# A change to a kernel

A Trainium2 kernel in Tile for eight cores. Each change is traced through the code before it is run; then its result is given, and at the end why.

## The inputs

From the reference program:

~~~python
kernel_name = 'mk_xattn_ffn_d1_seqx_r4_3b9cda'
~~~

The reference program's inputs, by name, type and shape, before any split over the cores:

~~~text
x: bfloat16 [8, 256, 512]
ctx_2048: bfloat16 [8, 256, 512]
mask_Bx1x2048_fk1: bfloat16 [8, 1, 512]
L0_xattn_Wq: bfloat16 [256, 256]
L0_xattn_bq: bfloat16 [256]
L0_xattn_Wk: bfloat16 [256, 256]
L0_xattn_bk: bfloat16 [256]
L0_xattn_Wv: bfloat16 [256, 256]
L0_xattn_bv: bfloat16 [256]
L0_ffn_router_w: bfloat16 [8, 512]
L0_ffn_shared_gate: bfloat16 [352, 512]
L0_ffn_shared_up: bfloat16 [352, 512]
L0_ffn_shared_down: bfloat16 [512, 352]
L0_ffn_w_gate: bfloat16 [8, 352, 512]
L0_ffn_w_up: bfloat16 [8, 352, 512]
L0_ffn_w_down: bfloat16 [8, 512, 352]
~~~

## The kernel

This version passes the check below.

~~~python
from contextlib import ExitStack
import concourse.bass as bass
import concourse.tile as tile
from concourse import mybir
from concourse.kernels.custom_comms.mesh import tile_mesh_allgather_device
AF = mybir.ActivationFunctionType
ALU = mybir.AluOpType
F32 = mybir.dt.float32
BF = mybir.dt.bfloat16
ENG = mybir.EngineType
P = 128
C = 256
T = 512
H = 16
D = 16
E = 8
I = 352
CH = (0, 128, 224)
KC = (P, 96, P)
CAP = 64
def input_shard_spec():
    ax = ("core_a", "core_b", "hbm")
    return {
        "x": (ax, None, None),
        "ctx_2048": (ax, None, None),
        "mask_Bx1x2048_fk1": (ax, None, None),
    }
def kernel(tc, ins, outs):
    nc = tc.nc
    x = ins["x"][0]
    ctx = ins["ctx_2048"][0]
    mask = ins["mask_Bx1x2048_fk1"][0]
    out = outs[0]
    with ExitStack() as st:
        cst = st.enter_context(tc.sbuf_pool(name="cst", bufs=1))
        wp = st.enter_context(tc.sbuf_pool(name="wp", bufs=1))
        act = st.enter_context(tc.sbuf_pool(name="act", bufs=1))
        wk = st.enter_context(tc.sbuf_pool(name="wk", bufs=2))
        pw = st.enter_context(tc.sbuf_pool(name="pw", bufs=3))
        ps_s = st.enter_context(tc.psum_pool(name="ps_s", bufs=5))
        ps_o = st.enter_context(tc.psum_pool(name="ps_o", bufs=1))
        ps_m = st.enter_context(tc.psum_pool(name="ps_m", bufs=2))
        x_sb = act.tile([P, 2, T], BF, name="x_sb")
        c_sb = act.tile([P, 2, T], BF, name="c_sb")
        rows = cst.tile([1, 3 * C + T], BF, name="rows")
        par = cst.tile([1, 2, P], BF, name="par")
        colf = cst.tile([P, 10], F32, name="colf")
        bqp = cst.tile([P, 1], F32, name="bqp")
        ones = cst.tile([P, P], BF, name="ones")
        rw_sb = cst.tile([E, T], BF, name="rw_sb")
        mhalf = cst.tile([P, 2], F32, name="mhalf")
        wT = {n: wp.tile([P, 2, C], BF, name="wT" + n) for n in "kqv"}
        qp = act.tile([P, 4, T], BF, name="qp")
        kp = act.tile([P, 2, T], BF, name="kp")
        va = act.tile([P, 4, H, 17], BF, name="va")
        qin = act.tile([P, 2, T], BF, name="qin")
        xin = act.tile([P, 4, 2, P], BF, name="xin")
        rw9 = cst.tile([P, 4, 9], BF, name="rw9")
        nsrw = cst.tile([P, E], F32, name="nsrw")
        warm = cst.tile([P, T], BF, name="warm")
        bvr = rows[:, 2 * C:3 * C]
        mrow = rows[:, 3 * C:3 * C + T]
        mTf = colf[:, 4:8]
        on2 = act.tile([P, 2, 4, 2, P], BF, name="on2")
        res = act.tile([P, 2, T], F32, name="res")
        osb = act.tile([P, 2, T], BF, name="osb")
        every = [act.tile([P, 8, T], BF, name=f"every{i}") for i in range(2)]
        wg = [wp.tile([P, 4, 2 * I], BF, name=f"wg{p}") for p in range(4)] + [wp.tile([P, 4, I], BF, name="wg4")]
        wu = [wp.tile([P, 4, 2 * I], BF, name=f"wu{p}") for p in range(4)] + [wp.tile([P, 4, I], BF, name="wu4")]
        wd = [wp.tile([P, 3, 2 * T], BF, name=f"wd{p}") for p in range(4)] + [wp.tile([P, 3, T], BF, name="wd4")]
        def load_w(p):
            if p == 4:
                sg, su, sd = ins["L0_ffn_shared_gate"], ins["L0_ffn_shared_up"], ins["L0_ffn_shared_down"]
            else:
                sg, su = (ins[n][2 * p:2 * p + 2].rearrange("e i h -> (e i) h") for n in ("L0_ffn_w_gate", "L0_ffn_w_up"))
                sd = ins["L0_ffn_w_down"][2 * p:2 * p + 2].rearrange("e h i -> (e h) i")
            nc.sync.dma_start_transpose(out=wg[p][:], in_=sg[:, :])
            nc.sync.dma_start_transpose(out=wu[p][:], in_=su[:, :])
            nc.sync.dma_start_transpose(out=wd[p][:, 0:2, :], in_=sd[:, 0:256])
            nc.sync.dma_start_transpose(out=wd[p][:, 2:3, :], in_=sd[:, 224:352])
        st.enter_context(tc.manual_schedule(engines={ENG.PE, ENG.Pool, ENG.SP}))
        nc.sync.dma_start(out=x_sb[:], in_=x.rearrange("(k p) t -> p k t", p=P))
        nc.scalar.dma_start(out=c_sb[:], in_=ctx.rearrange("(k p) t -> p k t", p=P))
        for n in "kqv":
            nc.sync.dma_start_transpose(out=wT[n][:], in_=ins["L0_xattn_W" + n][:, :])
        nc.scalar.dma_start(out=rw_sb[:], in_=ins["L0_ffn_router_w"][:, :])
        for p in (4, 0, 1, 2, 3):
            load_w(p)
        ident = cst.tile([P, P], BF, name="ident")
        triu = cst.tile([P, P], BF, name="triu")
        iot = cst.tile([P, E, CAP], BF, name="iot")
        nc.vector.memset(warm[:], 0.0)
        nc.vector.memset(ones[:], 1.0)
        nc.vector.memset(mhalf[:], -0.5)
        nc.vector.memset(rw9[:, :, 8:9], 1.0 / T)
        nc.vector.memset(par[:], 0.0)
        for q in range(2):
            nc.vector.memset(par[:, q, :].rearrange("p (j q d) -> p j q d", q=2, d=D)[:, :, q, :], 1.0)
        nc.gpsimd.dma_start(out=rows[:, 0:C], in_=ins["L0_xattn_bk"].rearrange("(o c) -> o c", o=1))
        nc.gpsimd.dma_start(out=rows[:, C:2 * C], in_=ins["L0_xattn_bq"].rearrange("(o c) -> o c", o=1))
        nc.gpsimd.dma_start(out=mrow, in_=mask[:, :])
        nc.gpsimd.dma_start(out=bvr, in_=ins["L0_xattn_bv"].rearrange("(o c) -> o c", o=1))
        nc.gpsimd.memset(ident[:], 1.0)
        nc.gpsimd.affine_select(out=ident[:], in_=ident[:], pattern=[[-1, P]], base=0,
                                channel_multiplier=1, compare_op=ALU.is_equal, fill=0.0)
        s6 = wk.tile([P, 2, 6], F32, name="s6a")
        mva = wk.tile([P, 2, 2], F32, name="mva")
        rsa = wk.tile([P, 2], F32, name="rsa")
        for k in range(2):
            nc.vector.bn_stats(out=s6[:, k, :], in_=x_sb[:, k, :])
        for k in range(2):
            nc.vector.bn_aggr(out=mva[:, k, :], in_=s6[:, k, :])
        nc.vector.tensor_scalar(out=rsa[:].unsqueeze(2), in0=mva[:, :, 1:2], scalar1=1e-5, scalar2=None, op0=ALU.add)
        nc.gpsimd.tensor_tensor(out=rsa[:], in0=rsa[:], in1=mhalf[:], op=ALU.pow)
        for k in range(2):
            nc.vector.tensor_scalar(out=qin[:, k, :], in0=x_sb[:, k, :], scalar1=mva[:, k, 0:1], scalar2=rsa[:, k:k + 1],
                                    op0=ALU.subtract, op1=ALU.mult)
        nc.gpsimd.memset(triu[:], 1.0)
        nc.gpsimd.affine_select(out=triu[:], in_=triu[:], pattern=[[1, P]], base=0,
                                channel_multiplier=-1, compare_op=ALU.is_ge, fill=0.0)
        nc.gpsimd.iota(iot[:], pattern=[[0, E], [1, CAP]], base=1, channel_multiplier=0,
                       allow_small_or_imprecise_dtypes=True)
        tail = [0, 0]
        def mt(shape, dt):
            if not tail[0]:
                return ps_m.tile(shape, dt, name="m")
            tail[1] += 1
            return ps_s.tile(shape, dt, name="s") if tail[1] % 7 < 5 else ps_m.tile(shape, dt, name="m")
        def evac(dst, src, n):
            if tail[0] and n % 2 == 0:
                nc.scalar.copy(out=dst, in_=src)
            else:
                nc.vector.tensor_copy(dst, src)
        def dummy(n, w=T):
            pt = ps_m.tile([P, T], F32, name="m")
            for _ in range(n):
                nc.tensor.matmul(pt[:, 0:w], lhsT=warm[:, 0:P], rhs=warm[:, 0:w], start=True, stop=True)
        def cols():
            pt = ps_m.tile([P, T], F32, name="m")
            srcs = [rows[:, n * P:(n + 1) * P] for n in range(4)] + [mrow[:, n * P:(n + 1) * P] for n in range(4)] + [par[:, q, :] for q in range(2)]
            for n, r in enumerate(srcs):
                nc.tensor.matmul(pt[:, n:n + 1], lhsT=r, rhs=ones[0:1, 0:1], start=True, stop=True)
            nc.vector.tensor_copy(colf[:], pt[:, 0:10])
            nc.vector.tensor_tensor(out=bqp[:], in0=colf[:, 2:3], in1=colf[:, 8:9], op=ALU.mult)
        def xtrans():
            pt = ps_m.tile([P, 4, 2, P], BF, name="m")
            for m in range(2):
                for t4 in range(4):
                    nc.tensor.transpose(pt[:, t4, m, :], x_sb[:, m, t4 * P:(t4 + 1) * P], ident[:])
            nc.scalar.copy(out=xin[:], in_=pt[:])
        def proj(n, src, f):
            pt = ps_m.tile([P, T], F32, name="m")
            for k in range(2):
                nc.tensor.matmul(pt[:], lhsT=wT[n][:, k, f * P:(f + 1) * P], rhs=src[:, k, :], start=(k == 0), stop=(k == 1))
            return pt
        def projk(f):
            pt = proj("k", c_sb, f)
            nc.vector.tensor_scalar(out=kp[:, f, :], in0=pt[:], scalar1=colf[:, f:f + 1], scalar2=None, op0=ALU.add)
        def projq(f):
            pt = proj("q", qin, f)
            for q in range(2):
                if f == 0 and q == 0:
                    nc.scalar.activation(out=qp[:, 0, :], in_=pt[:], func=AF.Identity, scale=colf[:, 8:9], bias=bqp[:])
                else:
                    nc.vector.tensor_scalar(out=qp[:, 2 * f + q, :], in0=pt[:], scalar1=colf[:, 2 + f:3 + f],
                                            scalar2=colf[:, 8 + q:9 + q], op0=ALU.add, op1=ALU.mult)
        def vproj(sc):
            pt = ps_m.tile([P, T], F32, name="m")
            for k in range(2):
                nc.tensor.matmul(pt[:, 0:C], lhsT=c_sb[:, k, sc * P:(sc + 1) * P], rhs=wT["v"][:, k, :],
                                 start=(k == 0), stop=False)
            nc.tensor.matmul(pt[:, 0:C], lhsT=ones[0:1, :], rhs=bvr, start=False, stop=True)
            nc.vector.tensor_scalar(out=va[:, sc, :, 0:16], in0=pt[:, 0:C].rearrange("p (h d) -> p h d", d=D),
                                    scalar1=mTf[:, sc:sc + 1], scalar2=None, op0=ALU.mult)
            nc.vector.tensor_copy(va[:, sc, :, 16:17], mTf[:, sc:sc + 1].unsqueeze(2).to_broadcast([P, H, 1]))
        def rwprep():
            rps = ps_m.tile([P, 4, E], BF, name="m")
            for k in range(4):
                nc.tensor.transpose(rps[:, k, :], rw_sb[:, k * P:(k + 1) * P], ident[0:E, 0:E])
            nc.vector.tensor_copy(rw9[:, :, 0:E], rps[:])
        def rwsum():
            pt = ps_m.tile([P, T], F32, name="m")
            for k in range(4):
                nc.tensor.matmul(pt[:, 0:E], lhsT=ones[:], rhs=rw9[:, k, 0:E], start=(k == 0), stop=(k == 3))
            nc.vector.tensor_scalar(out=nsrw[:], in0=pt[:, 0:E], scalar1=-1.0, scalar2=None, op0=ALU.mult)
        pes, ots = {}, {}
        def scores(i):
            g, sc = divmod(i, 4)
            pe = pes[i] = pw.tile([P, 4, T], BF, name="pe")
            for j in range(4):
                sps = ps_s.tile([P, T], F32, name="s")
                nc.tensor.matmul(sps[:], lhsT=kp[32 * j:32 * j + 32, g // 2, sc * P:(sc + 1) * P],
                                 rhs=qp[32 * j:32 * j + 32, g, :], start=True, stop=True)
                nc.scalar.activation(out=pe[:, j, :], in_=sps[:], func=AF.Exp, scale=0.25)
        def av(i):
            g, sc = divmod(i, 4)
            f, q = divmod(g, 2)
            if sc == 0:
                ots[g] = ps_o.tile([P, 4, 4, 17], F32, name="o")
            ot, pe = ots[g], pes.pop(i)
            for j in range(4):
                for t4 in range(4):
                    nc.tensor.matmul(ot[:, t4, j, :], lhsT=pe[:, j, t4 * P:(t4 + 1) * P], rhs=va[:, sc, 8 * f + 2 * j + q, :],
                                     start=(sc == 0 and j == 0 and t4 == 0), stop=(sc == 3 and j == 3 and t4 == 3),
                                     skip_group_check=True)
            if sc == 3:
                rc = wk.tile([P, 4, 4, 1], F32, name="rc")
                of = wk.tile([P, 4, 4, D], F32, name="of")
                nc.vector.tensor_scalar(out=rc[:], in0=ot[:, :, :, 16:17], scalar1=1e-37, scalar2=None, op0=ALU.max)
                nc.vector.reciprocal(rc[:], rc[:])
                nc.vector.tensor_tensor(out=rc[:], in0=rc[:], in1=mTf.unsqueeze(2).unsqueeze(3).to_broadcast([P, 4, 4, 1]), op=ALU.mult)
                nc.vector.tensor_tensor(out=of[:], in0=ot[:, :, :, 0:16], in1=rc[:].to_broadcast([P, 4, 4, D]), op=ALU.mult)
                hi, lo = (on2[:, n, :, f, :].rearrange("p k (j q d) -> p k j q d", q=2, d=D)[:, :, :, q, :] for n in range(2))
                nc.vector.tensor_copy(hi, of[:])
                nc.vector.tensor_tensor(out=lo, in0=of[:], in1=hi, op=ALU.subtract)
        def ffn_tile(m):
            lgs = wk.tile([P, 9], F32, name="lgs")
            lgm = wk.tile([P, E], F32, name="lgm")
            mx = wk.tile([P, 8], F32, name="mx")
            nm = wk.tile([P, 1], F32, name="nm")
            msk = wk.tile([P, E], BF, name="msk")
            pr = wk.tile([P, E], F32, name="pr")
            sm = wk.tile([P, 1], F32, name="sm")
            cbh = wk.tile([P, E], BF, name="cbh")
            posm = wk.tile([P, E], BF, name="posm")
            s6 = wk.tile([P, 6], F32, name="s6")
            mv = wk.tile([P, 2], F32, name="mv")
            rs = wk.tile([P, 1], F32, name="rs")
            rs1 = wk.tile([P, 1], F32, name="rs1")
            nmr = wk.tile([P, 1], F32, name="nmr")
            xb = wk.tile([P, T], BF, name="xb")
            xT = wk.tile([P, 4, P], BF, name="xT")
            oh = wk.tile([P, E, CAP], BF, name="oh")
            ohc = wk.tile([P, E, CAP], BF, name="ohc")
            ohT = wk.tile([P, 4, P], BF, name="ohT")
            xg = wk.tile([P, 4, E * CAP], BF, name="xg")
            ths = wk.tile([P, 3, P], F32, name="ths")
            hs = wk.tile([P, 3, P], BF, name="hs")
            ysb = wk.tile([P, 4, T], BF, name="ysb")
            xa = mt([P, T], F32)
            nc.tensor.matmul(xa[:], lhsT=ident[:], rhs=x_sb[:, m, :], start=True, stop=False, skip_group_check=True)
            for n in range(2):
                for t4 in range(4):
                    nc.tensor.matmul(xa[:, t4 * P:(t4 + 1) * P], lhsT=on2[:, n, t4, m, :], rhs=ident[:], start=False,
                                     stop=(n == 1), skip_group_check=True)
            lg = mt([P, T], F32)
            for n in range(3):
                for t4 in range(4):
                    lhsT = xin[:, t4, m, :] if n == 0 else on2[:, n - 1, t4, m, :]
                    nc.tensor.matmul(lg[:, 0:9], lhsT=lhsT, rhs=rw9[:, t4, :], start=(n == 0 and t4 == 0), stop=(n == 2 and t4 == 3))
            nc.vector.bn_stats(out=s6[:], in_=xa[:])
            nc.vector.tensor_copy(lgs[:], lg[:, 0:9])
            nc.vector.bn_aggr(out=mv[:], in_=s6[:])
            nc.vector.scalar_tensor_tensor(out=lgm[:], in0=nsrw[:], scalar=lgs[:, 8:9], in1=lgs[:, 0:E], op0=ALU.mult, op1=ALU.add)
            nc.vector.tensor_scalar(out=rs[:], in0=mv[:, 1:2], scalar1=1e-5, scalar2=None, op0=ALU.add)
            nc.gpsimd.tensor_tensor(out=rs[:], in0=rs[:], in1=mhalf[:, 0:1], op=ALU.pow)
            nc.vector.max(out=mx[:], in_=lgm[:])
            nc.vector.tensor_scalar(out=msk[:], in0=lgm[:], scalar1=mx[:, 1:2], scalar2=None, op0=ALU.is_ge)
            yield
            pp = mt([P, T], F32)
            nc.tensor.matmul(pp[:, 0:E], lhsT=triu[:], rhs=msk[:], start=True, stop=True)
            nc.vector.tensor_scalar(out=xb[:], in0=xa[:], scalar1=mv[:, 0:1], scalar2=rs[:], op0=ALU.subtract, op1=ALU.mult)
            nc.vector.tensor_tensor(out=posm[:], in0=pp[:, 0:E], in1=msk[:], op=ALU.mult)
            nc.vector.tensor_tensor(out=oh[:], in0=iot[:], in1=posm[:].unsqueeze(2).to_broadcast([P, E, CAP]), op=ALU.is_equal)
            nc.vector.tensor_scalar(out=rs1[:], in0=rs[:], scalar1=1.0, scalar2=None, op0=ALU.add)
            nc.vector.scalar_tensor_tensor(out=nmr[:], in0=mv[:, 0:1], scalar=-1.0, in1=rs[:], op0=ALU.mult, op1=ALU.mult)
            if m:
                nc.scalar.activation(out=res[:, m, :], in_=xa[:], func=AF.Identity, scale=rs1[:], bias=nmr[:])
            else:
                nc.vector.tensor_scalar(out=res[:, m, :], in0=xa[:], scalar1=rs1[:], scalar2=nmr[:], op0=ALU.mult, op1=ALU.add)
            yield
            xtp = mt([P, 4, P], BF)
            for t4 in range(4):
                nc.tensor.transpose(xtp[:, t4, :], xb[:, t4 * P:(t4 + 1) * P], ident[:])
            evac(xT[:], xtp[:], 0)
            yield
            for k in range(4):
                gx = mt([P, T], F32)
                nc.tensor.matmul(gx[:], lhsT=xb[:, k * P:(k + 1) * P], rhs=oh[:].rearrange("p e c -> p (e c)"), start=True, stop=True)
                evac(xg[:, k, :], gx[:], k + 1)
                if k % 2:
                    yield
            nc.vector.scalar_tensor_tensor(out=nm[:], in0=mx[:, 0:1], scalar=-1.0, in1=rs[:], op0=ALU.mult, op1=ALU.mult)
            nc.scalar.activation(out=pr[:], in_=lgm[:], func=AF.Exp, bias=nm[:], scale=rs[:], accum_out=sm[:])
            nc.vector.reciprocal(sm[:], sm[:])
            nc.vector.scalar_tensor_tensor(out=cbh[:], in0=pr[:], scalar=sm[:], in1=msk[:], op0=ALU.mult, op1=ALU.mult)
            nc.vector.tensor_tensor(out=ohc[:], in0=oh[:], in1=cbh[:].unsqueeze(2).to_broadcast([P, E, CAP]), op=ALU.mult)
            def shared(w):
                dst = mt([P, 3, P], F32)
                for j in range(3):
                    for k in range(4):
                        nc.tensor.matmul(dst[:, j, :], lhsT=w[:, k, CH[j]:CH[j] + P], rhs=xT[:, k, :], start=(k == 0), stop=(k == 3))
                return dst
            gs = shared(wg[4])
            nc.scalar.activation(out=ths[:], in_=gs[:], func=AF.Tanh, scale=0.5)
            yield
            us = shared(wu[4])
            nc.vector.scalar_tensor_tensor(out=hs[:], in0=ths[:], scalar=1.0, in1=us[:], op0=ALU.add, op1=ALU.mult)
            yield
            he = {}
            def down(p):
                yp = mt([P, T], F32)
                for j in range(3):
                    for h in range(2):
                        nc.tensor.matmul(yp[h * 64:h * 64 + 64, :], lhsT=he[p][0:KC[j], h, j, :],
                                         rhs=wd[p][0:KC[j], j, h * T:(h + 1) * T], start=(j == 0), stop=(j == 2))
                evac(ysb[:, p, :], yp[:], p)
            for e in range(E):
                p, h = divmod(e, 2)
                if h == 0:
                    he[p] = wk.tile([P, 2, 3, CAP], BF, name="he")
                gu = mt([P, 2, 3, CAP], F32)
                for w_i, w in enumerate((wg[p], wu[p])):
                    for j in range(3):
                        for k in range(4):
                            nc.tensor.matmul(gu[:, w_i, j, :], lhsT=w[:, k, h * I + CH[j]:h * I + CH[j] + P],
                                             rhs=xg[:, k, e * CAP:(e + 1) * CAP], start=(k == 0), stop=(k == 3))
                th = wk.tile([P, 3, CAP], F32, name="th")
                nc.scalar.activation(out=th[:], in_=gu[:, 0], func=AF.Tanh, scale=0.5)
                nc.vector.scalar_tensor_tensor(out=he[p][:, h], in0=th[:], scalar=1.0, in1=gu[:, 1], op0=ALU.add, op1=ALU.mult)
                yield
                if e == 0:
                    otp = mt([P, 4, P], BF)
                    for p4 in range(4):
                        nc.tensor.transpose(otp[:, p4, :], ohc[:, 2 * p4:2 * p4 + 2, :].rearrange("p e c -> p (e c)"), ident[:])
                    nc.vector.tensor_copy(ohT[:], otp[:])
                if e >= 2 and h == 0:
                    down(p - 1)
                    yield
            down(3)
            yield
            acc = mt([P, T], F32)
            for j in range(3):
                nc.tensor.matmul(acc[:], lhsT=hs[0:KC[j], j, :], rhs=wd[4][0:KC[j], j, :], start=(j == 0), stop=False)
            for p in range(4):
                nc.tensor.matmul(acc[:], lhsT=ohT[:, p, :], rhs=ysb[:, p, :], start=False, stop=(p == 3))
            nc.vector.scalar_tensor_tensor(out=osb[:, m, :], in0=acc[:], scalar=0.5, in1=res[:, m, :], op0=ALU.mult, op1=ALU.add)
        def send(m):
            tile_mesh_allgather_device(tc, every[m][:], osb[:, m, :], "R p f -> S p R f", replica_groups=[list(range(8))])
            nc.sync.dma_start(out=out[:, m * P:(m + 1) * P, :].rearrange("r p f -> p r f"), in_=every[m][:])
        f0, f1 = ffn_tile(0), ffn_tile(1)
        def step(f, n=1):
            for _ in range(n):
                next(f, None)
        fill = {0: [lambda: vproj(1)], 1: [lambda: vproj(2)], 2: [lambda: vproj(3), rwprep],
                3: [rwsum, lambda: dummy(1)], 4: [lambda: projk(1)], 5: [lambda: projq(1)],
                6: [lambda: dummy(2)], 7: [lambda: dummy(2)]}
        dummy(6)
        cols()
        xtrans()
        projk(0)
        dummy(2)
        projq(0)
        scores(0)
        vproj(0)
        plan = {8: 1, 9: 1, 10: 2, 11: 2, 12: 2, 13: 2, 14: 1, 15: 2}
        for i in range(16):
            if i < 15:
                scores(i + 1)
            av(i)
            for fn in fill.get(i, ()):
                fn()
            step(f0, plan.get(i, 0))
        tail[0] = 1
        for n0, n1 in ((1, 1), (2, 1), (2, 1), (1, 2), (1, 2), (1, 3), (0, 3), (0, 1), (1, 1)):
            step(f0, n0)
            step(f1, n1)
        step(f0, 30)
        step(f1, 30)
        send(0)
        send(1)
~~~

## The check

Each version is built for the chip and then run in the instruction-level simulator with its race detector on. The run must end, and the outputs must be finite and agree with the reference within bounds. A version can fail by a data race, a semaphore race, a deadlock, NaN or inf, wrong values, a read of memory that it has not written, or a refusal by the build. The simulator fills memory that was never written with NaN and refuses most reads of bytes that still belong to an earlier tile. Tile gives a tile its slot at its first write; tiles of one tag take their slots in the order in which the code first writes them, while other ready work may be reordered; a deadlock over slots is found when the kernel is built.

## Change 1, to the kernel above

~~~diff
--- before.py
+++ after.py
@@ -78,7 +78,7 @@
             nc.sync.dma_start_transpose(out=wu[p][:], in_=su[:, :])
             nc.sync.dma_start_transpose(out=wd[p][:, 0:2, :], in_=sd[:, 0:256])
             nc.sync.dma_start_transpose(out=wd[p][:, 2:3, :], in_=sd[:, 224:352])
-        st.enter_context(tc.manual_schedule(engines={ENG.PE, ENG.Pool, ENG.SP}))
+        st.enter_context(tc.manual_schedule(engines={ENG.PE, ENG.Pool, ENG.SP, ENG.DVE, ENG.Activation}))
         nc.sync.dma_start(out=x_sb[:], in_=x.rearrange("(k p) t -> p k t", p=P))
         nc.scalar.dma_start(out=c_sb[:], in_=ctx.rearrange("(k p) t -> p k t", p=P))
         for n in "kqv":
@@ -112,44 +112,42 @@
             nc.vector.bn_aggr(out=mva[:, k, :], in_=s6[:, k, :])
         nc.vector.tensor_scalar(out=rsa[:].unsqueeze(2), in0=mva[:, :, 1:2], scalar1=1e-5, scalar2=None, op0=ALU.add)
         nc.gpsimd.tensor_tensor(out=rsa[:], in0=rsa[:], in1=mhalf[:], op=ALU.pow)
-        for k in range(2):
-            nc.vector.tensor_scalar(out=qin[:, k, :], in0=x_sb[:, k, :], scalar1=mva[:, k, 0:1], scalar2=rsa[:, k:k + 1],
-                                    op0=ALU.subtract, op1=ALU.mult)
         nc.gpsimd.memset(triu[:], 1.0)
         nc.gpsimd.affine_select(out=triu[:], in_=triu[:], pattern=[[1, P]], base=0,
                                 channel_multiplier=-1, compare_op=ALU.is_ge, fill=0.0)
         nc.gpsimd.iota(iot[:], pattern=[[0, E], [1, CAP]], base=1, channel_multiplier=0,
                        allow_small_or_imprecise_dtypes=True)
-        tail = [0, 0]
+        PRO, ATT, TAIL = range(3)
+        phase = [PRO, 0]
         def mt(shape, dt):
-            if not tail[0]:
+            phase[1] += 1
+            if phase[0] == ATT or phase[0] == TAIL and phase[1] % 7 >= 5:
                 return ps_m.tile(shape, dt, name="m")
-            tail[1] += 1
-            return ps_s.tile(shape, dt, name="s") if tail[1] % 7 < 5 else ps_m.tile(shape, dt, name="m")
+            return ps_s.tile(shape, dt, name="s")
         def evac(dst, src, n):
-            if tail[0] and n % 2 == 0:
+            if phase[0] == TAIL and n % 2 == 0:
                 nc.scalar.copy(out=dst, in_=src)
             else:
                 nc.vector.tensor_copy(dst, src)
         def dummy(n, w=T):
-            pt = ps_m.tile([P, T], F32, name="m")
+            pt = mt([P, T], F32)
             for _ in range(n):
                 nc.tensor.matmul(pt[:, 0:w], lhsT=warm[:, 0:P], rhs=warm[:, 0:w], start=True, stop=True)
         def cols():
-            pt = ps_m.tile([P, T], F32, name="m")
+            pt = mt([P, T], F32)
             srcs = [rows[:, n * P:(n + 1) * P] for n in range(4)] + [mrow[:, n * P:(n + 1) * P] for n in range(4)] + [par[:, q, :] for q in range(2)]
             for n, r in enumerate(srcs):
                 nc.tensor.matmul(pt[:, n:n + 1], lhsT=r, rhs=ones[0:1, 0:1], start=True, stop=True)
             nc.vector.tensor_copy(colf[:], pt[:, 0:10])
             nc.vector.tensor_tensor(out=bqp[:], in0=colf[:, 2:3], in1=colf[:, 8:9], op=ALU.mult)
         def xtrans():
-            pt = ps_m.tile([P, 4, 2, P], BF, name="m")
+            pt = mt([P, 4, 2, P], BF)
             for m in range(2):
                 for t4 in range(4):
                     nc.tensor.transpose(pt[:, t4, m, :], x_sb[:, m, t4 * P:(t4 + 1) * P], ident[:])
             nc.scalar.copy(out=xin[:], in_=pt[:])
         def proj(n, src, f):
-            pt = ps_m.tile([P, T], F32, name="m")
+            pt = mt([P, T], F32)
             for k in range(2):
                 nc.tensor.matmul(pt[:], lhsT=wT[n][:, k, f * P:(f + 1) * P], rhs=src[:, k, :], start=(k == 0), stop=(k == 1))
             return pt
@@ -165,7 +163,7 @@
                     nc.vector.tensor_scalar(out=qp[:, 2 * f + q, :], in0=pt[:], scalar1=colf[:, 2 + f:3 + f],
                                             scalar2=colf[:, 8 + q:9 + q], op0=ALU.add, op1=ALU.mult)
         def vproj(sc):
-            pt = ps_m.tile([P, T], F32, name="m")
+            pt = mt([P, T], F32)
             for k in range(2):
                 nc.tensor.matmul(pt[:, 0:C], lhsT=c_sb[:, k, sc * P:(sc + 1) * P], rhs=wT["v"][:, k, :],
                                  start=(k == 0), stop=False)
@@ -174,12 +172,12 @@
                                     scalar1=mTf[:, sc:sc + 1], scalar2=None, op0=ALU.mult)
             nc.vector.tensor_copy(va[:, sc, :, 16:17], mTf[:, sc:sc + 1].unsqueeze(2).to_broadcast([P, H, 1]))
         def rwprep():
-            rps = ps_m.tile([P, 4, E], BF, name="m")
+            rps = mt([P, 4, E], BF)
             for k in range(4):
                 nc.tensor.transpose(rps[:, k, :], rw_sb[:, k * P:(k + 1) * P], ident[0:E, 0:E])
             nc.vector.tensor_copy(rw9[:, :, 0:E], rps[:])
         def rwsum():
-            pt = ps_m.tile([P, T], F32, name="m")
+            pt = mt([P, T], F32)
             for k in range(4):
                 nc.tensor.matmul(pt[:, 0:E], lhsT=ones[:], rhs=rw9[:, k, 0:E], start=(k == 0), stop=(k == 3))
             nc.vector.tensor_scalar(out=nsrw[:], in0=pt[:, 0:E], scalar1=-1.0, scalar2=None, op0=ALU.mult)
@@ -237,78 +235,72 @@
             ths = wk.tile([P, 3, P], F32, name="ths")
             hs = wk.tile([P, 3, P], BF, name="hs")
             ysb = wk.tile([P, 4, T], BF, name="ysb")
-            xa = mt([P, T], F32)
-            nc.tensor.matmul(xa[:], lhsT=ident[:], rhs=x_sb[:, m, :], start=True, stop=False, skip_group_check=True)
-            for n in range(2):
+            st8 = {}
+            def A():
+                xa = st8["xa"] = mt([P, T], F32)
+                lg = mt([P, T], F32)
+                nc.tensor.matmul(xa[:], lhsT=ident[:], rhs=x_sb[:, m, :], start=True, stop=False, skip_group_check=True)
+                for n in range(2):
+                    for t4 in range(4):
+                        nc.tensor.matmul(xa[:, t4 * P:(t4 + 1) * P], lhsT=on2[:, n, t4, m, :], rhs=ident[:], start=False,
+                                         stop=(n == 1), skip_group_check=True)
+                for n in range(3):
+                    for t4 in range(4):
+                        lhsT = xin[:, t4, m, :] if n == 0 else on2[:, n - 1, t4, m, :]
+                        nc.tensor.matmul(lg[:, 0:9], lhsT=lhsT, rhs=rw9[:, t4, :], start=(n == 0 and t4 == 0), stop=(n == 2 and t4 == 3))
+                nc.vector.bn_stats(out=s6[:], in_=xa[:])
+                nc.vector.tensor_copy(lgs[:], lg[:, 0:9])
+                nc.vector.bn_aggr(out=mv[:], in_=s6[:])
+                nc.vector.scalar_tensor_tensor(out=lgm[:], in0=nsrw[:], scalar=lgs[:, 8:9], in1=lgs[:, 0:E], op0=ALU.mult, op1=ALU.add)
+                nc.vector.tensor_scalar(out=rs[:], in0=mv[:, 1:2], scalar1=1e-5, scalar2=None, op0=ALU.add)
+                nc.gpsimd.tensor_tensor(out=rs[:], in0=rs[:], in1=mhalf[:, 0:1], op=ALU.pow)
+                nc.vector.max(out=mx[:], in_=lgm[:])
+                nc.vector.tensor_scalar(out=msk[:], in0=lgm[:], scalar1=mx[:, 1:2], scalar2=None, op0=ALU.is_ge)
+            def B():
+                xa = st8["xa"]
+                pp = mt([P, T], F32)
+                nc.tensor.matmul(pp[:, 0:E], lhsT=triu[:], rhs=msk[:], start=True, stop=True)
+                nc.vector.tensor_tensor(out=posm[:], in0=pp[:, 0:E], in1=msk[:], op=ALU.mult)
+                nc.vector.tensor_tensor(out=oh[:], in0=iot[:], in1=posm[:].unsqueeze(2).to_broadcast([P, E, CAP]), op=ALU.is_equal)
+                nc.vector.tensor_scalar(out=xb[:], in0=xa[:], scalar1=mv[:, 0:1], scalar2=rs[:], op0=ALU.subtract, op1=ALU.mult)
+                nc.vector.tensor_scalar(out=rs1[:], in0=rs[:], scalar1=1.0, scalar2=None, op0=ALU.add)
+                nc.vector.scalar_tensor_tensor(out=nmr[:], in0=mv[:, 0:1], scalar=-1.0, in1=rs[:], op0=ALU.mult, op1=ALU.mult)
+                nc.vector.scalar_tensor_tensor(out=nm[:], in0=mx[:, 0:1], scalar=-1.0, in1=rs[:], op0=ALU.mult, op1=ALU.mult)
+                if m:
+                    nc.scalar.activation(out=res[:, m, :], in_=xa[:], func=AF.Identity, scale=rs1[:], bias=nmr[:])
+                else:
+                    nc.vector.tensor_scalar(out=res[:, m, :], in0=xa[:], scalar1=rs1[:], scalar2=nmr[:], op0=ALU.mult, op1=ALU.add)
+            def C():
+                xtp = mt([P, 4, P], BF)
                 for t4 in range(4):
-                    nc.tensor.matmul(xa[:, t4 * P:(t4 + 1) * P], lhsT=on2[:, n, t4, m, :], rhs=ident[:], start=False,
-                                     stop=(n == 1), skip_group_check=True)
-            lg = mt([P, T], F32)
-            for n in range(3):
-                for t4 in range(4):
-                    lhsT = xin[:, t4, m, :] if n == 0 else on2[:, n - 1, t4, m, :]
-                    nc.tensor.matmul(lg[:, 0:9], lhsT=lhsT, rhs=rw9[:, t4, :], start=(n == 0 and t4 == 0), stop=(n == 2 and t4 == 3))
-            nc.vector.bn_stats(out=s6[:], in_=xa[:])
-            nc.vector.tensor_copy(lgs[:], lg[:, 0:9])
-            nc.vector.bn_aggr(out=mv[:], in_=s6[:])
-            nc.vector.scalar_tensor_tensor(out=lgm[:], in0=nsrw[:], scalar=lgs[:, 8:9], in1=lgs[:, 0:E], op0=ALU.mult, op1=ALU.add)
-            nc.vector.tensor_scalar(out=rs[:], in0=mv[:, 1:2], scalar1=1e-5, scalar2=None, op0=ALU.add)
-            nc.gpsimd.tensor_tensor(out=rs[:], in0=rs[:], in1=mhalf[:, 0:1], op=ALU.pow)
-            nc.vector.max(out=mx[:], in_=lgm[:])
-            nc.vector.tensor_scalar(out=msk[:], in0=lgm[:], scalar1=mx[:, 1:2], scalar2=None, op0=ALU.is_ge)
-            yield
-            pp = mt([P, T], F32)
-            nc.tensor.matmul(pp[:, 0:E], lhsT=triu[:], rhs=msk[:], start=True, stop=True)
-            nc.vector.tensor_scalar(out=xb[:], in0=xa[:], scalar1=mv[:, 0:1], scalar2=rs[:], op0=ALU.subtract, op1=ALU.mult)
-            nc.vector.tensor_tensor(out=posm[:], in0=pp[:, 0:E], in1=msk[:], op=ALU.mult)
-            nc.vector.tensor_tensor(out=oh[:], in0=iot[:], in1=posm[:].unsqueeze(2).to_broadcast([P, E, CAP]), op=ALU.is_equal)
-            nc.vector.tensor_scalar(out=rs1[:], in0=rs[:], scalar1=1.0, scalar2=None, op0=ALU.add)
-            nc.vector.scalar_tensor_tensor(out=nmr[:], in0=mv[:, 0:1], scalar=-1.0, in1=rs[:], op0=ALU.mult, op1=ALU.mult)
-            if m:
-                nc.scalar.activation(out=res[:, m, :], in_=xa[:], func=AF.Identity, scale=rs1[:], bias=nmr[:])
-            else:
-                nc.vector.tensor_scalar(out=res[:, m, :], in0=xa[:], scalar1=rs1[:], scalar2=nmr[:], op0=ALU.mult, op1=ALU.add)
-            yield
-            xtp = mt([P, 4, P], BF)
-            for t4 in range(4):
-                nc.tensor.transpose(xtp[:, t4, :], xb[:, t4 * P:(t4 + 1) * P], ident[:])
-            evac(xT[:], xtp[:], 0)
-            yield
-            for k in range(4):
-                gx = mt([P, T], F32)
-                nc.tensor.matmul(gx[:], lhsT=xb[:, k * P:(k + 1) * P], rhs=oh[:].rearrange("p e c -> p (e c)"), start=True, stop=True)
-                evac(xg[:, k, :], gx[:], k + 1)
-                if k % 2:
-                    yield
-            nc.vector.scalar_tensor_tensor(out=nm[:], in0=mx[:, 0:1], scalar=-1.0, in1=rs[:], op0=ALU.mult, op1=ALU.mult)
-            nc.scalar.activation(out=pr[:], in_=lgm[:], func=AF.Exp, bias=nm[:], scale=rs[:], accum_out=sm[:])
-            nc.vector.reciprocal(sm[:], sm[:])
-            nc.vector.scalar_tensor_tensor(out=cbh[:], in0=pr[:], scalar=sm[:], in1=msk[:], op0=ALU.mult, op1=ALU.mult)
-            nc.vector.tensor_tensor(out=ohc[:], in0=oh[:], in1=cbh[:].unsqueeze(2).to_broadcast([P, E, CAP]), op=ALU.mult)
+                    nc.tensor.transpose(xtp[:, t4, :], xb[:, t4 * P:(t4 + 1) * P], ident[:])
+                evac(xT[:], xtp[:], 0)
+            def G(n):
+                for k in (2 * n, 2 * n + 1):
+                    gx = mt([P, T], F32)
+                    nc.tensor.matmul(gx[:], lhsT=xb[:, k * P:(k + 1) * P], rhs=oh[:].rearrange("p e c -> p (e c)"), start=True, stop=True)
+                    evac(xg[:, k, :], gx[:], k + 1)
+            def W():
+                nc.scalar.activation(out=pr[:], in_=lgm[:], func=AF.Exp, bias=nm[:], scale=rs[:], accum_out=sm[:])
+                nc.vector.reciprocal(sm[:], sm[:])
+                nc.vector.scalar_tensor_tensor(out=cbh[:], in0=pr[:], scalar=sm[:], in1=msk[:], op0=ALU.mult, op1=ALU.mult)
+                nc.vector.tensor_tensor(out=ohc[:], in0=oh[:], in1=cbh[:].unsqueeze(2).to_broadcast([P, E, CAP]), op=ALU.mult)
             def shared(w):
                 dst = mt([P, 3, P], F32)
                 for j in range(3):
                     for k in range(4):
                         nc.tensor.matmul(dst[:, j, :], lhsT=w[:, k, CH[j]:CH[j] + P], rhs=xT[:, k, :], start=(k == 0), stop=(k == 3))
                 return dst
-            gs = shared(wg[4])
-            nc.scalar.activation(out=ths[:], in_=gs[:], func=AF.Tanh, scale=0.5)
-            yield
-            us = shared(wu[4])
-            nc.vector.scalar_tensor_tensor(out=hs[:], in0=ths[:], scalar=1.0, in1=us[:], op0=ALU.add, op1=ALU.mult)
-            yield
-            he = {}
-            def down(p):
-                yp = mt([P, T], F32)
-                for j in range(3):
-                    for h in range(2):
-                        nc.tensor.matmul(yp[h * 64:h * 64 + 64, :], lhsT=he[p][0:KC[j], h, j, :],
-                                         rhs=wd[p][0:KC[j], j, h * T:(h + 1) * T], start=(j == 0), stop=(j == 2))
-                evac(ysb[:, p, :], yp[:], p)
-            for e in range(E):
+            def S1():
+                gs = shared(wg[4])
+                nc.scalar.activation(out=ths[:], in_=gs[:], func=AF.Tanh, scale=0.5)
+            def S2():
+                us = shared(wu[4])
+                nc.vector.scalar_tensor_tensor(out=hs[:], in0=ths[:], scalar=1.0, in1=us[:], op0=ALU.add, op1=ALU.mult)
+            def ex(e):
                 p, h = divmod(e, 2)
                 if h == 0:
-                    he[p] = wk.tile([P, 2, 3, CAP], BF, name="he")
+                    st8[p] = wk.tile([P, 2, 3, CAP], BF, name="he")
                 gu = mt([P, 2, 3, CAP], F32)
                 for w_i, w in enumerate((wg[p], wu[p])):
                     for j in range(3):
@@ -317,55 +309,66 @@
                                              rhs=xg[:, k, e * CAP:(e + 1) * CAP], start=(k == 0), stop=(k == 3))
                 th = wk.tile([P, 3, CAP], F32, name="th")
                 nc.scalar.activation(out=th[:], in_=gu[:, 0], func=AF.Tanh, scale=0.5)
-                nc.vector.scalar_tensor_tensor(out=he[p][:, h], in0=th[:], scalar=1.0, in1=gu[:, 1], op0=ALU.add, op1=ALU.mult)
-                yield
-                if e == 0:
-                    otp = mt([P, 4, P], BF)
-                    for p4 in range(4):
-                        nc.tensor.transpose(otp[:, p4, :], ohc[:, 2 * p4:2 * p4 + 2, :].rearrange("p e c -> p (e c)"), ident[:])
-                    nc.vector.tensor_copy(ohT[:], otp[:])
-                if e >= 2 and h == 0:
-                    down(p - 1)
-                    yield
-            down(3)
-            yield
-            acc = mt([P, T], F32)
-            for j in range(3):
-                nc.tensor.matmul(acc[:], lhsT=hs[0:KC[j], j, :], rhs=wd[4][0:KC[j], j, :], start=(j == 0), stop=False)
+                nc.vector.scalar_tensor_tensor(out=st8[p][:, h], in0=th[:], scalar=1.0, in1=gu[:, 1], op0=ALU.add, op1=ALU.mult)
+            def O():
+                otp = mt([P, 4, P], BF)
+                for p4 in range(4):
+                    nc.tensor.transpose(otp[:, p4, :], ohc[:, 2 * p4:2 * p4 + 2, :].rearrange("p e c -> p (e c)"), ident[:])
+                nc.vector.tensor_copy(ohT[:], otp[:])
+            def dn(p):
+                yp = mt([P, T], F32)
+                for j in range(3):
+                    for h in range(2):
+                        nc.tensor.matmul(yp[h * 64:h * 64 + 64, :], lhsT=st8[p][0:KC[j], h, j, :],
+                                         rhs=wd[p][0:KC[j], j, h * T:(h + 1) * T], start=(j == 0), stop=(j == 2))
+                evac(ysb[:, p, :], yp[:], p + 1)
+            def Z():
+                acc = mt([P, T], F32)
+                for p in (0, 1, 2, 4, 3):
+                    if p < 4:
+                        nc.tensor.matmul(acc[:], lhsT=ohT[:, p, :], rhs=ysb[:, p, :], start=(p == 0), stop=(p == 3))
+                        continue
+                    for j in range(3):
+                        nc.tensor.matmul(acc[:], lhsT=hs[0:KC[j], j, :], rhs=wd[4][0:KC[j], j, :], start=False, stop=False)
+                nc.vector.scalar_tensor_tensor(out=osb[:, m, :], in0=acc[:], scalar=0.5, in1=res[:, m, :], op0=ALU.mult, op1=ALU.add)
+            table = dict(A=A, B=B, C=C, G0=lambda: G(0), G1=lambda: G(1), W=W, S1=S1, S2=S2, O=O, Z=Z)
+            for e in range(E):
+                table[f"e{e}"] = lambda e=e: ex(e)
             for p in range(4):
-                nc.tensor.matmul(acc[:], lhsT=ohT[:, p, :], rhs=ysb[:, p, :], start=False, stop=(p == 3))
-            nc.vector.scalar_tensor_tensor(out=osb[:, m, :], in0=acc[:], scalar=0.5, in1=res[:, m, :], op0=ALU.mult, op1=ALU.add)
+                table[f"d{p}"] = lambda p=p: dn(p)
+            return table
         def send(m):
             tile_mesh_allgather_device(tc, every[m][:], osb[:, m, :], "R p f -> S p R f", replica_groups=[list(range(8))])
             nc.sync.dma_start(out=out[:, m * P:(m + 1) * P, :].rearrange("r p f -> p r f"), in_=every[m][:])
-        f0, f1 = ffn_tile(0), ffn_tile(1)
-        def step(f, n=1):
-            for _ in range(n):
-                next(f, None)
-        fill = {0: [lambda: vproj(1)], 1: [lambda: vproj(2)], 2: [lambda: vproj(3), rwprep],
-                3: [rwsum, lambda: dummy(1)], 4: [lambda: projk(1)], 5: [lambda: projq(1)],
-                6: [lambda: dummy(2)], 7: [lambda: dummy(2)]}
-        dummy(6)
+        tiles = ffn_tile(0), ffn_tile(1)
+        def run(names):
+            for name in names.split():
+                tiles[int(name[-1])][name[:-2]]()
+        dummy(8)
         cols()
         xtrans()
+        for k in range(2):
+            nc.vector.tensor_scalar(out=qin[:, k, :], in0=x_sb[:, k, :], scalar1=mva[:, k, 0:1], scalar2=rsa[:, k:k + 1],
+                                    op0=ALU.subtract, op1=ALU.mult)
         projk(0)
-        dummy(2)
         projq(0)
         scores(0)
+        phase[0] = ATT
         vproj(0)
-        plan = {8: 1, 9: 1, 10: 2, 11: 2, 12: 2, 13: 2, 14: 1, 15: 2}
+        fill = {0: [lambda: vproj(1), lambda: dummy(1)], 1: [lambda: vproj(2), lambda: dummy(1)], 2: [lambda: vproj(3), rwprep],
+                3: [rwsum, lambda: dummy(2)], 4: [lambda: projk(1), lambda: dummy(1)], 5: [lambda: projq(1), lambda: dummy(1)],
+                6: [lambda: dummy(2)], 7: [lambda: dummy(2)]}
+        plan = {8: "A.0", 9: "B.0", 10: "G0.0 C.0", 11: "G1.0 W.0", 12: "e0.0 e1.0 O.0", 13: "d0.0 S1.0", 14: "e2.0", 15: "e3.0"}
         for i in range(16):
             if i < 15:
                 scores(i + 1)
+            else:
+                run("d1.0 S2.0")
             av(i)
             for fn in fill.get(i, ()):
                 fn()
-            step(f0, plan.get(i, 0))
-        tail[0] = 1
-        for n0, n1 in ((1, 1), (2, 1), (2, 1), (1, 2), (1, 2), (1, 3), (0, 3), (0, 1), (1, 1)):
-            step(f0, n0)
-            step(f1, n1)
-        step(f0, 30)
-        step(f1, 30)
+            run(plan.get(i, ""))
+        phase[0] = TAIL
+        run("e4.0 e5.0 A.1 d2.0 e6.0 B.1 e7.0 C.1 G0.1 G1.1 d3.0 W.1 S1.1 e0.1 e1.1 Z.0 O.1 e2.1 d0.1 e3.1 e4.1 d1.1 e5.1 e6.1 d2.1 e7.1 S2.1 d3.1 Z.1")
         send(0)
         send(1)
~~~

### Trace

1. Hunks in order.
 - `manual_schedule` gains `ENG.DVE` and `ENG.Activation`, so every engine keeps program order.
 - The two `qin` writes leave the prologue.
 - `tail` becomes `phase`. `mt` picks tag "s" (5 banks) in PRO, "m" (2 banks) in ATT, and a mix by `phase[1] % 7` in TAIL.
 - `dummy`, `cols`, `xtrans`, `proj`, `vproj`, `rwprep` and `rwsum` take their PSUM from `mt`.
 - `ffn_tile` becomes a table of blocks A, B, C, G, W, S1, S2, ex, O, dn, Z. `xa` and the `he` tiles pass through `st8`.
 - Z reorders its accumulation; `dn` uses `evac(..., p + 1)`.
 - The driver: `dummy(8)`, `qin` after `xtrans()`, new `fill` and `plan`, `run("d1.0 S2.0")` at i = 15, and a TAIL string.

2. Does moving `qin` leave a reader before its writer? The writes now follow `xtrans()` and precede `projk(0)` and `projq(0)`. Their operands are `mva`, from `bn_aggr`, and `rsa`, from the Pool `pow`, both earlier. The first reader is `proj("q", qin, f)` in `projq(0)`. In order. On DVE the neighbours are the `colf` copy and `bqp` before, and the `kp` write after; nothing waits on a later instruction.

3. PRO banks. `dummy(8)`, `cols`, `xtrans`, `projk(0)`, `projq(0)` take five "s" tiles, then `scores(0)` takes four more. The `xtrans` tile is 4·2·128·2 = 2048 bytes, exactly one bank. Each tile's readers are written before the next block's tile. `projq(0)` has one ACT reader and one DVE reader, both before `scores(0)`. The fifth and later tiles find released slots. The bank total is 5 + 1 + 2 = 8, unchanged.

4. ATT with two "m" banks: can A.0 and B.0 lock? A takes `xa` and `lg`, so both slots are held. `nc.vector.tensor_copy(lgs[:], lg[:, 0:9])` is the only reader of `lg`, and it stands in A. B then asks for `pp` while `xa` is still needed by `xb` and `res`. On DVE `posm` now precedes `xb`, so `pp` must not wait for `xa`. Slots come from a free pool and the freed one is that of `lg`, so `pp` gets it; `xa` is released by `xb` and `res`. No cycle under free-pool allocation. Between i = 8 and i = 9 no fill takes an "m" tile.

5. TAIL: `xa` of tile 1 stays live over `d2.0`, `e6.0` and `pp`. Every other tile there is read out within its own block, so at most two or three are live, spread over 5 + 2 banks. No lock over slots is visible.

6. Z: `for p in (0, 1, 2, 4, 3)` starts at p = 0, adds 1 and 2, then the three `hs` products with `start=False`, then p = 3 with `stop`. That is one group in one bank, cleared once. The Trainium skill's PSUM page says a matmul without the first flag adds where the bit is set, so the sum has the same seven terms. The order of terms is harmless.

7. Block order for tile 0, first trips. A.0 at i = 8 comes after `av(8)`. It reads `on2[:, n, t4, 0, :]`, which is f = 0, filled by g = 0 and 1, complete at `av(7)`. B.0 at 9 writes `xb`, `oh`, `nm`. At 10, G0.0 and C.0 read `xb` and `oh`. At 11, G1.0 finishes `xg` and W.0 writes `ohc`. At 12, e0.0 and e1.0 fill both halves of `st8[0]`, and O.0 reads `ohc`. At 13, d0.0 reads `st8[0]` with both halves written, then S1.0 runs. All in order.

8. Last trips. At i = 14, `run("e2.0")` ends the trip: `divmod(2, 2)` = (1, 0), so `st8[1]` is created as a new `he` tile of shape [128, 2, 3, 64], and only `st8[1][:, 0]` is written. At i = 15 the branch `i < 15` is false, so `run("d1.0 S2.0")` is emitted first; then `av(15)`; then `run(plan.get(i, ""))`, which is "e3.0". Does d1.0 need e3.0? `dn(1)` has `for h in range(2)` with `lhsT=st8[p][0:KC[j], h, j, :]`, so it reads `st8[1][:, 1]`. The writer of that half is `ex(3)`: `divmod(3, 2)` = (1, 1), through `nc.vector.scalar_tensor_tensor(out=st8[p][:, h], ...)`. That stands after d1.0 in the program.

9. Could a schedule still put e3.0 first? Dependencies are taken from the traced order, so d1.0's read precedes the write and e3.0's write is a write after read. PE order is also held to program order. No reordering repairs it.

10. What bytes does d1.0 find? Tag "he" has `bufs=2`. The first tile, p = 0, is written at e0.0. The second, p = 1, is first written at e2.0. If it takes the other slot, that slot has had no earlier tile, and its h = 1 half (3·64·2 = 384 bytes per partition) has never been written. If it takes the slot released after d0.0, those bytes hold another tile's data. Either is a read of bytes this tile never wrote. Pool `wk` stays open throughout, so no other pool has put data there.

11. Consequence if the read is not refused: NaN goes into `yp[64:128, :]`, through `evac` into `ysb[64:128, 1, :]`, and in Z.0 `ohT[:, 1, :]` times that makes `acc` NaN on all rows, hence `osb` and the output. The unwritten read is the origin.

12. Remaining order. d2.0 follows e4.0 and e5.0; d3.0 follows e6.0 and e7.0. For tile 1, d0.1 follows e1.1, d1.1 follows e3.1, d2.1 follows e5.1, d3.1 follows e7.1. S2.1 precedes Z.1; W.1 precedes O.1. The `he` slots: p2.0 after d0.0, p3.0 after d1.0, p0.1 after d2.0, p1.1 after d3.0, p2.1 after d0.1, p3.1 after d1.1. Only d1.0 is out of place.

13. Weighing. Slot order and PSUM sharing appear sound. The d1.0 read before e3.0 is certain on every schedule and is met at i = 15, well before any output. The forecast is a read of never-written SBUF in the down projection of expert pair 1, with NaN as the nearest alternative report.

Verdict before the run: it reads memory that it has not written, or goes out of bounds (chance of passing: 3 in 100).

### Result

The version read memory that it had not written, or went out of bounds.

~~~text
concourse.bass_interp.WorkerFailure: Worker process crashed during simulation: 1 (exit code 1), 2 (exit code 1), 3 (exit code 1), 4 (exit code 1), 5 (exit code 1), 6 (exit code 1), 7 (exit code 1), 8 (exit code 1)
Worker 1 raised RuntimeError: Attempt to read data for sbuf tensor he_988 (id: 123) accessed memory that's uninitialized
(The other workers' errors are in this exception's `raised`, and on stderr.)
~~~

## Trying a fix

Steps 8 to 10 found it: the message's sbuf tensor he_988 is a tile of tag "he", and its uninitialized bytes fit the unwritten half `st8[1][:, 1]`. The line `run("d1.0 S2.0")` sets it off. A repair must place e3.0 before d1.0; swapping the two names does so.

~~~diff
--- before.py
+++ after.py
@@ -359,10 +359,10 @@
                 3: [rwsum, lambda: dummy(2)], 4: [lambda: projk(1), lambda: dummy(1)], 5: [lambda: projq(1), lambda: dummy(1)],
                 6: [lambda: dummy(2)], 7: [lambda: dummy(2)]}
-        plan = {8: "A.0", 9: "B.0", 10: "G0.0 C.0", 11: "G1.0 W.0", 12: "e0.0 e1.0 O.0", 13: "d0.0 S1.0", 14: "e2.0", 15: "e3.0"}
+        plan = {8: "A.0", 9: "B.0", 10: "G0.0 C.0", 11: "G1.0 W.0", 12: "e0.0 e1.0 O.0", 13: "d0.0 S1.0", 14: "e2.0", 15: "d1.0"}
         for i in range(16):
             if i < 15:
                 scores(i + 1)
             else:
-                run("d1.0 S2.0")
+                run("e3.0 S2.0")
             av(i)
             for fn in fill.get(i, ()):
~~~

Both halves of the second "he" tile are now written, by e2.0 and e3.0, before d1.0 reads them, and d1.0 still precedes e6.0. Each swapped block takes one "m" bank and reads it out itself, so two banks suffice. The remaining risk is a wrong value later in the TAIL order that the early stop hid; the recounted order of both tiles shows none. Chance of passing: 90 in 100.

The patched version passed the check.

The passing run confirms the order e2.0, e3.0, d1.0 and shows no deadlock or wrong value behind the first fault; it was not run on a chip. The swap cures the fault by program order alone: d1.0's read now stands after both writes, so it waits for them. It gives up d1.0 ahead of `av(15)`, a place that e3.0 now fills. Running e3.0 at i = 14, after e2.0, looks possible too and would leave d1.0 in that place, but was not tested.

## Why change 1 failed

The rule comes from the code: `dn(p)` consumes both halves of a pair, and `ex(e)` writes one half each, so a pair's `dn` has to follow both of its `ex` blocks. In the kernel before the change, `if e >= 2 and h == 0: down(p - 1)` ran pair 1 at e = 4, after e = 3.

The result on a chip would be wrong too (not run): since the write follows the read, leftover SBUF bytes would enter `ysb` and the output.

The trace in hindsight. Steps 8 to 10 decided it.

Step 3 is false in "The fifth and later tiles find released slots": with 5 buffers, `dummy(8)`, `cols`, `xtrans`, `projk(0)` and `projq(0)` take one tile each, so only from the sixth tile, the first tile of `scores(0)`, is a released slot needed. The verdict did not rest on it.

The word "uninitialized" favours step 10's first case, a fresh slot, over leftover data. Step 11's NaN path was not reached. Step 4 rests partly on how the allocator picks a freed slot; the patched version keeps A.0 and B.0 where they were and passed, so that doubt is settled for the build and simulator.

To carry over. When a loop's stages are turned into named blocks run from hand-written strings, list for each consumer block every block that writes its operand, and check that all of them, both halves of a pair included, come earlier in the emitted order, branches of the last trip too.
